# A change to a kernel

A Trainium2 kernel in Tile for eight cores. Each change is traced through the code before it is run; then its result is given, and at the end why.

## The inputs

From the reference program:

~~~python
kernel_name = 'mk_perceiver_d1_seqx_r2_924c67'
~~~

The reference program's inputs, by name, type and shape, before any split over the cores:

~~~text
x: bfloat16 [16, 128, 512]
ctx_1024: bfloat16 [16, 2048, 512]
L0_xattn_wq: bfloat16 [512, 512]
L0_xattn_bq: bfloat16 [512]
L0_xattn_wk: bfloat16 [512, 512]
L0_xattn_bk: bfloat16 [512]
L0_xattn_wv: bfloat16 [512, 512]
L0_xattn_bv: bfloat16 [512]
L0_xattn_wo: bfloat16 [512, 512]
L0_xattn_bo: bfloat16 [512]
L0_attn_ln1_scale: bfloat16 [512]
L0_attn_ln1_bias: bfloat16 [512]
L0_attn_wq: bfloat16 [512, 16, 32]
L0_attn_wk: bfloat16 [512, 16, 32]
L0_attn_wv: bfloat16 [512, 16, 32]
L0_attn_wo: bfloat16 [16, 32, 512]
L0_attn_ln2_scale: bfloat16 [512]
L0_attn_ln2_bias: bfloat16 [512]
L0_attn_w1: bfloat16 [512, 2048]
L0_attn_b1: bfloat16 [2048]
L0_attn_w2: bfloat16 [2048, 512]
L0_attn_b2: bfloat16 [512]
L0_ffn_w_gate: bfloat16 [1408, 512]
L0_ffn_w_up: bfloat16 [1408, 512]
L0_ffn_w_down: bfloat16 [512, 1408]
~~~

## The kernel

This version passes the check below.

~~~python
import concourse.bass as bass
import concourse.tile as tile
from concourse import mybir
from concourse.libnrt import PhysicalAddress
from concourse.replica_groups import get_dma_mask_from_physical, logical_to_physical_core_id
F32 = mybir.dt.float32
BF = mybir.dt.bfloat16
ALU = mybir.AluOpType
AF = mybir.ActivationFunctionType
AX = mybir.AxisListType
ET = mybir.EngineType
ALLC = ("core_a", "core_b", "hbm")
GROUPS = [list(range(8))]
NB = 2
S = 2048
SCALE = 1.0 / (32.0 ** 0.5)
C6 = (1.0 / 6.0) * (1.0 + 2.0 ** -22)
def input_shard_spec():
    return {
        "x": (ALLC, None, None),
        "ctx_1024": (ALLC, None, None),
        "L0_ffn_w_gate": (ALLC, None),
        "L0_ffn_w_up": (ALLC, None),
        "L0_ffn_w_down": (ALLC, None),
    }
def kernel(tc, ins, outs):
    nc = tc.nc
    out = outs[0]
    V, A, P, T, SY = nc.vector, nc.scalar, nc.gpsimd, nc.tensor, nc.sync
    from contextlib import ExitStack
    with ExitStack() as st:
        sb = st.enter_context(tc.sbuf_pool(name="sb", bufs=1))
        sb2 = st.enter_context(tc.sbuf_pool(name="sb2", bufs=2))
        sbc = st.enter_context(tc.sbuf_pool(name="sbc", bufs=8))
        ps_o = st.enter_context(tc.psum_pool(name="ps_o", bufs=2))
        ps_w = st.enter_context(tc.psum_pool(name="ps_w", bufs=2))
        att = ExitStack()
        ps_s = att.enter_context(tc.psum_pool(name="ps_s", bufs=1))
        sb3 = att.enter_context(tc.sbuf_pool(name="sb3", bufs=2))
        sb4 = att.enter_context(tc.sbuf_pool(name="sb4", bufs=1))
        tp = [None, None]
        ms = st.enter_context(tc.manual_schedule(engines={ET.PE, ET.Activation, ET.DVE, ET.Pool}))
        ident = sb.tile([128, 128], BF, name="ident")
        P.memset(ident[:], 1.0)
        P.affine_select(out=ident[:], in_=ident[:], compare_op=ALU.is_equal, fill=0.0, base=0,
                        pattern=[[-1, 128]], channel_multiplier=1)
        mhalf = sb.tile([128, 2], F32, name="mhalf")
        P.memset(mhalf[:], -0.5)
        nmask = sb.tile([128, 128], BF, name="nmask")
        P.memset(nmask[:], 0.0)
        P.affine_select(out=nmask[:], in_=nmask[:], compare_op=ALU.is_ge, fill=-1e30, base=0,
                        pattern=[[1, 128]], channel_multiplier=-1)
        VVt = [sb4.tile([128, 4, 16, 33], BF, name=f"VV{i}") for i in range(2)]
        for t in VVt:
            P.memset(t[:, :, :, 32:33], 1.0)
        xs = sb.tile([128, NB, 512], BF, name="xs")
        ctx_raw = []
        def load_ctx(n, split=1):
            src = ins["ctx_1024"][n // 4, :, :].rearrange("(p n) h -> p n h", n=16)
            t = sbc.tile([128, 4, 512], BF, name="ctxraw")
            w = 4 // split
            c = n % 4
            for i in range(split):
                SY.dma_start(out=t[:, i * w:(i + 1) * w, :], in_=src[:, c * 4 + i * w:c * 4 + (i + 1) * w, :])
            ctx_raw.append(t)
        def load_w(key, rr=None):
            t = sb.tile([128, 4, 512], BF, name=dict(L0_attn_wo="w_L0_xattn_wq").get(key, "w_" + key))
            ap = ins[key]
            flat = ap.rearrange(rr) if rr else ap
            SY.dma_start(out=t[:], in_=flat.rearrange("(k p) n -> p k n", p=128))
            return t
        load_ctx(0, 2)
        xsrc = ins["x"][:, :, :].rearrange("b p h -> p b h")
        A.dma_start(out=xs[:, 0, :], in_=xsrc[:, 0, :])
        rowsA = sb.tile([8, 128], BF, name="rowsA")
        rowsB = sb.tile([36, 128], BF, name="rowsB")
        r0 = 0
        OFF = {}
        for key, nr in [("L0_xattn_bk", 4), ("L0_xattn_bq", 4), ("L0_xattn_bv", 4), ("L0_attn_ln1_scale", 4),
                        ("L0_attn_ln1_bias", 4), ("L0_attn_ln2_scale", 4), ("L0_attn_ln2_bias", 4), ("L0_attn_b1", 16)]:
            OFF[key] = r0
            r0 += nr
        def load_row(eng, key, nr):
            o = OFF[key]
            dst = rowsA[o:o + nr, :] if o < 8 else rowsB[o - 8:o - 8 + nr, :]
            eng.dma_start(out=dst, in_=ins[key][:].rearrange("(g p) -> g p", p=128))
        load_row(A, "L0_xattn_bk", 4)
        load_row(A, "L0_xattn_bq", 4)
        A.dma_start(out=xs[:, 1, :], in_=xsrc[:, 1, :])
        wk = load_w("L0_xattn_wk")
        wq = load_w("L0_xattn_wq")
        wv = load_w("L0_xattn_wv")
        for n in range(1, 4):
            load_ctx(n)
        for key, nr in [("L0_xattn_bv", 4), ("L0_attn_ln1_scale", 4), ("L0_attn_ln1_bias", 4), ("L0_attn_ln2_scale", 4),
                        ("L0_attn_ln2_bias", 4), ("L0_attn_b1", 16)]:
            load_row(SY, key, nr)
        wsh = sb.tile([128, 4096], BF, name="gat")
        gsh = wsh[0:88, 0:1024].rearrange("p (j h) -> p j h", j=2)
        ush = wsh[0:88, 1024:2048].rearrange("p (j h) -> p j h", j=2)
        dsh = wsh[0:64, 2048:3456]
        SY.dma_start(out=gsh, in_=ins["L0_ffn_w_gate"][:, :].rearrange("(p j) h -> p j h", j=2))
        SY.dma_start(out=ush, in_=ins["L0_ffn_w_up"][:, :].rearrange("(p j) h -> p j h", j=2))
        SY.dma_start(out=dsh, in_=ins["L0_ffn_w_down"][:, :])
        load_ctx(4)
        load_ctx(5)
        wo = load_w("L0_xattn_wo")
        bo_b = sb.tile([128, 512], BF, name="bo_b")
        SY.dma_start(out=bo_b[:], in_=ins["L0_xattn_bo"][:].unsqueeze(0).broadcast_to([128, 512]))
        b2_b = sb.tile([128, 512], BF, name="b2_b")
        SY.dma_start(out=b2_b[:], in_=ins["L0_attn_b2"][:].unsqueeze(0).broadcast_to([128, 512]))
        aq = load_w("L0_attn_wq", "d h m -> d (h m)")
        ak = load_w("L0_attn_wk", "d h m -> d (h m)")
        av = load_w("L0_attn_wv", "d h m -> d (h m)")
        load_ctx(6)
        load_ctx(7)
        ao = load_w("L0_attn_wo", "h m d -> (h m) d")
        w1, w2 = [], []
        for c in range(4):
            t = sbc.tile([128, 4, 512], BF, name="ctxraw")
            SY.dma_start(out=t[:], in_=ins["L0_attn_w1"][:, c * 512:(c + 1) * 512].rearrange("(k p) n -> p k n", p=128))
            w1.append(t)
        for c in range(4):
            t = sbc.tile([128, 4, 512], BF, name="ctxraw")
            SY.dma_start(out=t[:], in_=ins["L0_attn_w2"][c * 512:(c + 1) * 512, :].rearrange("(k p) n -> p k n", p=128))
            w2.append(t)
        cols = sb.tile([128, 44], F32, name="cols")
        def col(key, i):
            o = OFF[key] + i
            return cols[:, o:o + 1]
        def ln_stats(src, tag):
            st6 = sb2.tile([128, 6], F32, name="st6")
            V.bn_stats(st6[:], src)
            mv = sb2.tile([128, 2], F32, name="mv")
            V.bn_aggr(mv[:], st6[:])
            return mv
        def rstd_of(mv, specs, tag):
            n = len(specs)
            ve = sb2.tile([128, n], F32, name="ve")
            for i, (m, a) in enumerate(specs):
                V.tensor_scalar(out=ve[:, i:i + 1], in0=mv[:, 1:2], scalar1=m, scalar2=a, op0=ALU.mult, op1=ALU.add)
            r = sb2.tile([128, n], F32, name="rstd")
            P.tensor_tensor(out=r[:], in0=ve[:], in1=mhalf[:, 0:n], op=ALU.pow)
            return r
        def quant_scale(src, npart, n, b=0):
            nb = n // 16
            s3 = src.rearrange("p (b k) -> p b k", k=16)
            am = sb2.tile([npart, nb], F32, name=f"q_am{b}")
            V.tensor_reduce(out=am[:], in_=s3, axis=AX.X, op=ALU.max, apply_absolute_value=True)
            sc = sb2.tile([npart, nb], F32, name=f"q_sc{b}")
            V.tensor_scalar(out=sc[:], in0=am[:], scalar1=C6, scalar2=1e-12, op0=ALU.mult, op1=ALU.max)
            inv = sb2.tile([npart, nb], F32, name=f"q_inv{b}")
            V.reciprocal(inv[:], sc[:])
            bc = lambda t: t[:].unsqueeze(2).broadcast_to([npart, nb, 16])
            return s3, bc(sc), bc(inv)
        def quant_fin(a, m, sc, dst, E):
            for _ in range(2):
                V.scalar_tensor_tensor(out=a, in0=m, scalar=6291456.0, in1=a, op0=ALU.max, op1=ALU.subtract)
            E.tensor_tensor(out=dst.rearrange("p (b k) -> p b k", k=16), in0=a.rearrange("p (b k) -> p b k", k=16), in1=sc, op=ALU.mult)
        QT, xnTs, xns = [None, None], [None, None], [None, None]
        def q_ln(b):
            mv = ln_stats(xs[:, b, :], "q")
            r = rstd_of(mv, [(1.0, 1e-5)], "q")
            xn = xns[b] = sb2.tile([128, 512], BF, name="xn")
            V.tensor_scalar(out=xn[:], in0=xs[:, b, :], scalar1=mv[:, 0:1], scalar2=r[:, 0:1], op0=ALU.subtract, op1=ALU.mult)
        def q_tr(b):
            p = ps_w.tile([128, 4, 128], BF, name="pw")
            for i in range(4):
                T.transpose(p[:, i, :], xns[b][:, i * 128:(i + 1) * 128], ident[:])
            xnTs[b] = sb2.tile([128, 4, 128], BF, name="xnT")
            V.tensor_copy(xnTs[b][:], p[:])
        def q_mm(b):
            pq = ps_w.tile([128, 4, 128], F32, name="pw")
            for g in range(4):
                for k in range(4):
                    T.matmul(pq[:, g, :], lhsT=wq[:, k, g * 128:(g + 1) * 128], rhs=xnTs[b][:, k, :], start=(k == 0), stop=(k == 3))
            QT[b] = sb.tile([128, 4, 128], BF, name=f"QT{b}")
            for g in range(4):
                V.tensor_scalar(out=QT[b][:, g, :], in0=pq[:, g, :], scalar1=col("L0_xattn_bq", g), scalar2=None, op0=ALU.add)
        KTs, VVs, cTs, Os = {}, {}, {}, [None, None]
        def pT(n, hp):
            def f():
                if hp == 0:
                    cTs[n] = sb3.tile([128, 4, 512], BF, name="ctxT")
                p = ps_w.tile([128, 2, 512], BF, name="pw")
                for hh in range(2):
                    for j in range(4):
                        T.transpose(p[:, hh, j * 128:(j + 1) * 128],
                                    ctx_raw[n][:, j, (hp * 2 + hh) * 128:(hp * 2 + hh + 1) * 128], ident[:])
                V.tensor_copy(cTs[n][:, hp * 2:hp * 2 + 2, :], p[:])
            return f
        def pK(n, g):
            def f():
                if g == 0:
                    KTs[n] = sb3.tile([128, 4, 512], BF, name="KT")
                p = ps_w.tile([128, 512], F32, name="pw")
                for k in range(4):
                    T.matmul(p[:], lhsT=wk[:, k, g * 128:(g + 1) * 128], rhs=cTs[n][:, k, :], start=(k == 0), stop=(k == 3))
                if n == 0 or g == 2:
                    V.tensor_scalar(out=KTs[n][:, g, :], in0=p[:], scalar1=col("L0_xattn_bk", g), scalar2=None, op0=ALU.add)
                else:
                    A.activation(out=KTs[n][:, g, :], in_=p[:], func=AF.Identity, bias=col("L0_xattn_bk", g))
            return f
        def pV(n, j):
            def f():
                VVs[n] = VVt[n % 2]
                p = ps_w.tile([128, 512], F32, name="pw")
                for k in range(4):
                    T.matmul(p[:], lhsT=cTs[n][:, k, j * 128:(j + 1) * 128], rhs=wv[:, k, :], start=(k == 0), stop=(k == 3))
                src = p[:].rearrange("p (h d) -> p h d", d=32)
                V.tensor_copy(VVs[n][:, j, :, 0:32], src)
            return f
        def scores(n, j):
            b = n // 4
            sps = ps_s.tile([128, 4, 512], F32, name="S")
            for g in range(4):
                for r in range(4):
                    T.matmul(sps[:, r, g * 128:(g + 1) * 128], lhsT=KTs[n][32 * r:32 * r + 32, g, j * 128:j * 128 + 128],
                             rhs=QT[b][32 * r:32 * r + 32, g, :], start=True, stop=True)
            pr = sb3.tile([128, 4, 4, 128], BF, name="Pr")
            A.activation(out=pr[:].rearrange("p r g q -> p r (g q)"), in_=sps[:], func=AF.Exp, scale=SCALE)
            return pr
        def pv(n, j, pr):
            b, kt = n // 4, (n % 4) * 4 + j
            if kt == 0:
                Os[b] = [ps_o.tile([128, 512], F32, name="Ob") for _ in range(2)]
            O = Os[b]
            for r in range(4):
                for g in range(4):
                    h = 4 * g + r
                    slot = r * 4 + g
                    o = O[slot // 8][:, (slot % 8) * 33:(slot % 8) * 33 + 33]
                    T.matmul(o, lhsT=pr[:, r, g, :], rhs=VVs[n][:, j, h, :], start=(kt == 0 and slot % 8 == 0), stop=(kt == 15),
                             skip_group_check=True)
        def heads_out(O, dst):
            d5 = dst.rearrange("p (g r d) -> p r g d", g=4, r=4)
            for bk in range(2):
                o4 = O[bk][:, 0:264].rearrange("p (s d) -> p s d", d=33)
                rl = sb2.tile([128, 8], F32, name="rl")
                V.reciprocal(rl[:], o4[:, :, 32])
                for rr in range(2):
                    V.tensor_tensor(out=d5[:, bk * 2 + rr], in0=o4[:, rr * 4:rr * 4 + 4, 0:32],
                                    in1=rl[:, rr * 4:rr * 4 + 4].unsqueeze(2).broadcast_to([128, 4, 32]), op=ALU.mult)
        wmine = sb.tile([128, 2112], BF, name="wmine")
        wall = sb.tile([128, 8, 2112], BF, name="wall")
        def ffn_weights():
            qa = sb.tile([88, 1024], F32, name="qa_w")
            qm = sb.tile([88, 1024], F32, name="qm_w")
            jobs = [(wsh[0:88, 0:1024], 88, 1024), (wsh[0:88, 1024:2048], 88, 1024),
                    (wsh[0:64, 2048:2752], 64, 704), (wsh[0:64, 2752:3456], 64, 704)]
            for i, (qd, npt, n) in enumerate(jobs):
                yield
                s3, sc, inv = quant_scale(qd, npt, n)
                a, m = qa[0:npt, 0:n], qm[0:npt, 0:n]
                a3 = a.rearrange("p (b k) -> p b k", k=16)
                P.tensor_tensor(out=a3, in0=s3, in1=inv, op=ALU.mult)
                yield
                yield
                A.activation(out=m, in_=a, func=AF.Abs, scale=4194304.0)
                P.tensor_scalar(out=m, in0=m, scalar1=6291456.0, scalar2=None, op0=ALU.max)
                P.tensor_tensor(out=a, in0=a, in1=m, op=ALU.add)
                P.tensor_tensor(out=a, in0=a, in1=m, op=ALU.subtract)
                P.tensor_tensor(out=qd.rearrange("p (b k) -> p b k", k=16), in0=a3, in1=sc, op=ALU.mult)
            yield
            for i in range(2):
                qd = wsh[0:88, i * 1024:(i + 1) * 1024]
                dst = wmine[:, i * 704:(i + 1) * 704].rearrange("p (k c j) -> p j k c", k=4, j=2)
                for j in range(2):
                    p = ps_w.tile([128, 4, 88], BF, name="pw")
                    for k in range(4):
                        T.transpose(p[:, k, :], qd[:, j * 512 + k * 128:j * 512 + (k + 1) * 128], ident[0:88, 0:88])
                    V.tensor_copy(dst[:, j], p[:])
                    yield
            yield
            yield
            dst = wmine[:, 1408:2112].rearrange("p (i d) -> p i d", d=64)
            p = ps_w.tile([128, 11, 64], BF, name="pw")
            for i in range(11):
                T.transpose(p[:, i, :], dsh[:, i * 128:(i + 1) * 128], ident[0:64, 0:64])
            V.tensor_copy(dst, p[:])
            yield
            with tc.collective(replica_groups=GROUPS, shared_outs=[wall[:]], sems=1) as cc:
                (recv,) = cc.sems
                inc = cc.remote_dma_broadcast_einops(wall[:], wmine[:], remote_sem=recv, repeat="R p f -> S p R f")
                cc.wait_inc(recv, inc, acquire=[wall[:]])
        outs_sb = sb.tile([128, NB, 512], BF, name="outs_sb")
        sbt2 = [None, None]
        ps_t = [None]
        late = [False]
        ffnA = {}
        def tail(b):
            sbt = tp[b]
            cnt = [0]
            def wt(sh, dt=F32):
                cnt[0] += 1
                if b == 0:
                    return ps_w.tile(sh, dt, name="pw")
                if cnt[0] % (4 if late[0] else 3) == 1:
                    return ps_o.tile(sh, dt, name="Ob")
                if late[0] and cnt[0] % 4 == 3:
                    return ps_w.tile(sh, dt, name="pw")
                return ps_t[0].tile(sh, dt, name="pt")
            def warm(n):
                if b == 1:
                    p = wt([128, 512])
                    for _ in range(n):
                        T.matmul(p[:], lhsT=ident[:], rhs=wo[:, 0, :], start=True, stop=True)
            def tr4(src, n=4):
                p = wt([128, n, 128], BF)
                for i in range(n):
                    T.transpose(p[:, i, :], src[:, i * 128:(i + 1) * 128], ident[:])
                return p
            def affine4(dst, p, s, o):
                for k in range(4):
                    if k < 2:
                        V.tensor_scalar(out=dst[:, k, :], in0=p[:, k, :], scalar1=col(s, k), scalar2=col(o, k), op0=ALU.mult, op1=ALU.add)
                    else:
                        A.activation(out=dst[:, k, :], in_=p[:, k, :], func=AF.Identity, scale=col(s, k), bias=col(o, k))
            def halves(dst, p):
                V.tensor_copy(dst[:, 0:2], p[:, 0:2])
                A.copy(dst[:, 2:4], p[:, 2:4])
            xb = sbt.tile([128, 512], F32, name="xb")
            P.tensor_tensor(out=xb[:], in0=xs[:, b, :], in1=bo_b[:], op=ALU.add)
            va = sbt.tile([128, 16, 33], BF, name="va")
            P.memset(va[:, :, 32:33], 1.0)
            ao_ = sbt.tile([128, 512], BF, name="ao_")
            heads_out(Os[b], ao_[:])
            warm(5)
            if b == 1:
                dm = sb2.tile([128, 1], F32, name="dm")
                A.activation(out=dm[:], in_=cols[:, 0:1], func=AF.Gelu_apprx_tanh)
            yield
            p = tr4(ao_[:])
            aoT = sbt.tile([128, 4, 128], BF, name="aoT")
            for k in range(4):
                if k < 2:
                    V.tensor_scalar(out=aoT[:, k, :], in0=p[:, k, :], scalar1=col("L0_xattn_bv", k), scalar2=None, op0=ALU.add)
                else:
                    A.activation(out=aoT[:, k, :], in_=p[:, k, :], func=AF.Identity, bias=col("L0_xattn_bv", k))
            yield
            pw = wt([128, 512])
            for k in range(4):
                T.matmul(pw[:], lhsT=aoT[:, k, :], rhs=wo[:, k, :], start=(k == 0), stop=(k == 3))
            warm(10)
            x1 = sbt.tile([128, 512], F32, name="x1")
            V.tensor_tensor(out=x1[:], in0=pw[:], in1=xb[:], op=ALU.add)
            mv = ln_stats(x1[:], "l1")
            r = rstd_of(mv, [(1.0, 1e-5), (1.0 + 1e-6, 1e-11)], "l1")
            yield
            z = sbt.tile([128, 512], BF, name="z")
            V.tensor_scalar(out=z[:], in0=x1[:], scalar1=mv[:, 0:1], scalar2=r[:, 1:2], op0=ALU.subtract, op1=ALU.mult)
            y0 = sbt.tile([128, 512], F32, name="y0")
            P.tensor_scalar(out=y0[:], in0=x1[:], scalar1=mv[:, 0:1], scalar2=r[:, 0:1], op0=ALU.subtract, op1=ALU.mult)
            base = sbt.tile([128, 512], F32, name="xb")
            P.tensor_tensor(out=base[:], in0=x1[:], in1=b2_b[:], op=ALU.add)
            yield
            p = tr4(z[:])
            zT = sbt.tile([128, 4, 128], BF, name="zT")
            affine4(zT, p, "L0_attn_ln1_scale", "L0_attn_ln1_bias")
            yield
            qk = []
            for w, nm in ((aq, "fq"), (ak, "fk")):
                pq = wt([128, 4, 128])
                for g in range(4):
                    for k in range(4):
                        T.matmul(pq[:, g, :], lhsT=w[:, k, g * 128:(g + 1) * 128], rhs=zT[:, k, :], start=(k == 0), stop=(k == 3))
                f = sbt.tile([128, 4, 128], BF, name=nm)
                V.tensor_scalar(out=f[:], in0=pq[:], scalar1=0.0, scalar2=0.001, op0=ALU.max, op1=ALU.add)
                qk.append(f)
            yield
            fq, fk = qk
            pv_ = wt([128, 512])
            for k in range(4):
                T.matmul(pv_[:], lhsT=zT[:, k, :], rhs=av[:, k, :], start=(k == 0), stop=(k == 3))
            A.copy(va[:, :, 0:32], pv_[:].rearrange("p (h d) -> p h d", d=32))
            yield
            am = sbt.tile([128, 4, 4, 128], BF, name="am")
            for rr in range(4):
                bank = wt([128, 512])
                T.matmul(bank[:].rearrange("p (g q) -> p g q", g=4), lhsT=ident[:], rhs=nmask[:].unsqueeze(1).broadcast_to([128, 4, 128]),
                         start=True, stop=False, skip_group_check=True)
                for g in range(4):
                    T.matmul(bank[:, g * 128:(g + 1) * 128], lhsT=fk[32 * rr:32 * rr + 32, g, :],
                             rhs=fq[32 * rr:32 * rr + 32, g, :], start=False, stop=True, skip_group_check=True)
                dst = am[:, rr].rearrange("p g q -> p (g q)")
                if rr % 2 == 0:
                    V.tensor_scalar(out=dst, in0=bank[:], scalar1=0.0, scalar2=None, op0=ALU.max)
                else:
                    A.activation(out=dst, in_=bank[:], func=AF.Relu)
                if rr % 2:
                    yield
            O = [wt([128, 512]) for _ in range(2)]
            for rr in range(4):
                for g in range(4):
                    slot = rr * 4 + g
                    T.matmul(O[slot // 8][:, (slot % 8) * 33:(slot % 8) * 33 + 33], lhsT=am[:, rr, g, :], rhs=va[:, 4 * g + rr, :],
                             start=True, stop=True, skip_group_check=True)
            at = sbt.tile([128, 512], BF, name="ao_")
            heads_out(O, at[:])
            warm(4)
            yield
            p = tr4(at[:])
            atT = sbt.tile([128, 4, 128], BF, name="aoT")
            halves(atT, p)
            yield
            pw = wt([128, 512])
            for k in range(4):
                T.matmul(pw[:], lhsT=atT[:, k, :], rhs=ao[:, k, :], start=(k == 0), stop=(k == 3))
            warm(10)
            xa = sbt.tile([128, 512], F32, name="xa")
            V.tensor_tensor(out=xa[:], in0=pw[:], in1=y0[:], op=ALU.add)
            mv = ln_stats(xa[:], "l2")
            r = rstd_of(mv, [(1.0, 1e-6)], "l2")
            P.tensor_tensor(out=base[:], in0=base[:], in1=xa[:], op=ALU.add)
            yield
            y = sbt.tile([128, 512], BF, name="z")
            V.tensor_scalar(out=y[:], in0=xa[:], scalar1=mv[:, 0:1], scalar2=r[:, 0:1], op0=ALU.subtract, op1=ALU.mult)
            yield
            p = tr4(y[:])
            yT = sbt.tile([128, 4, 128], BF, name="zT")
            affine4(yT, p, "L0_attn_ln2_scale", "L0_attn_ln2_bias")
            warm(2)
            yield
            u = sbt.tile([128, 16, 128], BF, name="u")
            o1 = OFF["L0_attn_b1"]
            for mq in range(4):
                pm = wt([128, 4, 128])
                for mi in range(4):
                    for k in range(4):
                        T.matmul(pm[:, mi, :], lhsT=w1[mq][:, k, mi * 128:(mi + 1) * 128], rhs=yT[:, k, :], start=(k == 0), stop=(k == 3))
                V.tensor_tensor(out=u[:, mq * 4:mq * 4 + 4, :], in0=pm[:],
                                in1=cols[:, o1 + mq * 4:o1 + mq * 4 + 4].unsqueeze(2).broadcast_to([128, 4, 128]), op=ALU.add)
                if b == 1:
                    A.activation(out=u[:, mq * 4:mq * 4 + 4, :], in_=u[:, mq * 4:mq * 4 + 4, :], func=AF.Gelu_apprx_tanh)
                yield
            if b == 0:
                A.activation(out=u[:], in_=u[:], func=AF.Gelu_apprx_tanh)
                yield
            pw = wt([128, 512])
            for m in range(16):
                T.matmul(pw[:], lhsT=u[:, m, :], rhs=w2[m // 4][:, m % 4, :], start=(m == 0), stop=(m == 15))
                if m == 7:
                    yield
            if b == 1:
                dm = sb2.tile([128, 1], F32, name="dm")
                A.activation(out=dm[:], in_=cols[:, 0:1], func=AF.Silu)
            warm(20)
            x2 = sbt.tile([128, 512], F32, name="x1")
            V.tensor_tensor(out=x2[:], in0=pw[:], in1=base[:], op=ALU.add)
            mv = ln_stats(x2[:], "l3")
            r = rstd_of(mv, [(1.0, 1e-5)], "l3")
            yield
            x3 = sbt.tile([128, 512], F32, name="xb")
            V.tensor_scalar(out=x3[:], in0=x2[:], scalar1=mv[:, 0:1], scalar2=r[:, 0:1], op0=ALU.subtract, op1=ALU.mult)
            xq = sbt.tile([128, 512], BF, name="z")
            qa = sbt.tile([128, 512], F32, name="xa")
            s3, sc, inv = quant_scale(x3[:], 128, 512, b)
            yield
            V.tensor_tensor(out=qa[:].rearrange("p (b k) -> p b k", k=16), in0=s3, in1=inv, op=ALU.mult)
            A.activation(out=x3[:], in_=qa[:], func=AF.Abs, scale=4194304.0)
            yield
            quant_fin(qa[:], x3[:], sc, xq[:], V)
            yield
            p = tr4(xq[:])
            xqT = sbt.tile([128, 4, 128], BF, name="zT")
            halves(xqT, p)
            yield
            hq = sbt.tile([128, 1408], BF, name="hq")
            hqT = sbt.tile([128, 11, 128], BF, name="hqT")
            hs = {}
            def gu_mm(rp):
                pg, pu = wt([128, 352]), wt([128, 352])
                for p, o in ((pg, 0), (pu, 704)):
                    for k in range(4):
                        T.matmul(p[:].rearrange("p (a c) -> p a c", a=2), lhsT=xqT[:, k, :],
                                 rhs=wall[:, 2 * rp:2 * rp + 2, o + k * 176:o + (k + 1) * 176], start=(k == 0), stop=(k == 3))
                return pg, pu
            def gu_s(rp, pg, pu):
                th = sbt2[b].tile([128, 352], F32, name="th")
                if b == 0:
                    A.activation(out=th[:], in_=pg[:], func=AF.Tanh, scale=0.5)
                else:
                    A.activation(out=th[:], in_=pg[:], func=AF.Silu)
                hs[rp] = (th, pg, pu)
            def gu_a(rp):
                th, pg, pu = hs[rp]
                h = sbt2[b].tile([128, 352], F32, name="h")
                if b == 0:
                    V.scalar_tensor_tensor(out=h[:], in0=th[:], scalar=1.0, in1=pg[:], op0=ALU.add, op1=ALU.mult)
                    V.scalar_tensor_tensor(out=h[:], in0=h[:], scalar=0.5, in1=pu[:], op0=ALU.mult, op1=ALU.mult)
                else:
                    V.tensor_tensor(out=h[:], in0=th[:], in1=pu[:], op=ALU.mult)
                s3, sc, inv = quant_scale(h[:], 128, 352, b)
                a = th[:]
                P.tensor_tensor(out=a.rearrange("p (b k) -> p b k", k=16), in0=s3, in1=inv, op=ALU.mult)
                hs[rp] = (a, h[:], sc)
            def gu_c(rp):
                a, m, sc = hs[rp]
                A.activation(out=m, in_=a, func=AF.Abs, scale=4194304.0)
            def gu_b(rp):
                a, m, sc = hs[rp]
                quant_fin(a, m, sc, hq[:, rp * 352:(rp + 1) * 352], P if b == 1 and rp < 3 else V)
            def gu_t(rp):
                done, new = rp * 352 // 128, (rp + 1) * 352 // 128
                p = tr4(hq[:, done * 128:new * 128], new - done)
                A.copy(hqT[:, done:new, :], p[:])
            def down(rp, pw):
                for i in range(rp * 352 // 128, (rp + 1) * 352 // 128):
                    T.matmul(pw[:], lhsT=hqT[:, i, :], rhs=wall[:, :, 1408 + i * 64:1408 + (i + 1) * 64], start=(i == 0), stop=(i == 10))
            def fin(pw):
                V.tensor_tensor(out=outs_sb[:, b, :], in0=pw[:], in1=x2[:], op=ALU.add)
            if b == 0:
                ffnA.update(mm=gu_mm, s=gu_s, a=gu_a, c=gu_c, b=gu_b, t=gu_t, down=down, fin=fin, wt=wt)
                yield "ffn"
                return
            for rp in range(3):
                gu_s(rp, *gu_mm(rp))
            g3 = gu_mm(3)
            gu_a(0)
            gu_c(0)
            for rp in range(4):
                if rp < 3:
                    gu_a(rp + 1)
                    gu_c(rp + 1)
                gu_b(rp)
                if rp == 0:
                    gu_s(3, *g3)
                if rp > 0:
                    gu_t(rp - 1)
                if rp == 1:
                    pw = wt([128, 512])
                if rp > 1:
                    down(rp - 2, pw)
            gu_t(3)
            down(2, pw)
            down(3, pw)
            fin(pw)
        def gather_out(b):
            gat = sb.tile([128, 8, 512], BF, name="gat")
            with tc.collective(replica_groups=GROUPS, shared_outs=[gat[:]], sems=1) as cc:
                (recv,) = cc.sems
                inc = cc.remote_dma_broadcast_einops(gat[:], outs_sb[:, b, :], remote_sem=recv, repeat="R p f -> S p R f")
                cc.wait_inc(recv, inc, acquire=[gat[:]])
            SY.dma_start(out=out[:, :, :].rearrange("(r b) p h -> b p r h", b=NB)[b], in_=gat[:])
        def send_out(b, gat):
            with tc.collective(replica_groups=GROUPS, shared_outs=[gat[:]], sems=1) as cc:
                (recv,) = cc.sems
                for arm in tc.SwitchCoreId([ET.Pool]):
                    rank = arm.logical % 8
                    phys = logical_to_physical_core_id(arm.logical - rank, arm.node_id_4)
                    pa = PhysicalAddress.from_phys(phys, node_id=arm.node_id_4)
                    cc.remote_dma(gat[:, rank, :], outs_sb[:, b, :], remote_sem=recv, pid=pa.pnc, routing_id=pa.rid,
                                  dma_engine_mask=get_dma_mask_from_physical(int(arm) % 128, phys))
                    if rank == 0:
                        total = sum(bin(get_dma_mask_from_physical(
                            logical_to_physical_core_id(arm.logical + r, arm.node_id_4), phys)).count("1") for r in range(8))
                        cc.wait_inc(recv, total, acquire=[gat[:]])
            SY.dma_start(out=out[:, :, :].rearrange("(r b) p h -> b p r h", b=NB)[b], in_=gat[:])
        def load_cols(rt, n, o):
            pt = ps_w.tile([128, n], BF, name="pw")
            T.transpose(pt[:], rt[:], ident[0:n, 0:n])
            V.tensor_copy(cols[:, o:o + n], pt[:])
        def warm0(n):
            p = ps_w.tile([128, 128], F32, name="pw")
            for _ in range(n):
                T.matmul(p[:], lhsT=ident[:], rhs=ident[:], start=True, stop=True)
        warm0(32)
        q_ln(0)
        pT(0, 0)()
        pT(0, 1)()
        load_cols(rowsA, 8, 0)
        q_tr(0)
        q_ln(1)
        warm0(8)
        for g in range(4):
            pK(0, g)()
        q_mm(0)
        fw = ffn_weights()
        tA = None
        def ta(m=1):
            for _ in range(m):
                if tA is not None:
                    next(tA, None)
        for n in range(7):
            nk = [[], [0], [1], [2, 3]]
            for j in range(4):
                pr = scores(n, j)
                pV(n, j)()
                if j == 0:
                    pT(n + 1, 0)()
                    pT(n + 1, 1)()
                ta()
                for g in nk[j]:
                    pK(n + 1, g)()
                if n == 6:
                    pV(7, j)()
                if n < 4:
                    next(fw, None)
                if n == 1 and j == 0:
                    load_cols(rowsB, 36, 8)
                if n == 2 and j == 0:
                    q_tr(1)
                if n == 2 and j == 1:
                    q_mm(1)
                pv(n, j, pr)
                ta()
            if n == 3:
                for _ in fw:
                    pass
                tp[0] = st.enter_context(tc.sbuf_pool(name="tpA", bufs=1, side="right"))
                sbt2[0] = st.enter_context(tc.sbuf_pool(name="tpA2", bufs=2, side="right"))
                tA = tail(0)
                next(tA)
        print("left", sum(1 for _ in tA))
        F = ffnA
        for j in range(4):
            pr = scores(7, j)
            if j > 0:
                F["c"](j - 1)
            F["s"](j, *F["mm"](j))
            if j > 0:
                F["b"](j - 1)
            F["a"](j)
            if j > 1:
                F["t"](j - 2)
            pv(7, j, pr)
        att.close()
        tp[1] = st.enter_context(tc.sbuf_pool(name="tpB", bufs=1, reuse_waits="tile"))
        sbt2[1] = st.enter_context(tc.sbuf_pool(name="tpB2", bufs=3, reuse_waits="tile"))
        ps_t[0] = st.enter_context(tc.psum_pool(name="ps_t", bufs=4, reuse_waits="tile"))
        tB = tail(1)
        gatB = tp[1].tile([128, 8, 512], BF, name="gatB")
        P.memset(gatB[:], 0.0)
        F["c"](3)
        next(tB)
        F["t"](2)
        next(tB)
        next(tB)
        F["b"](3)
        next(tB)
        next(tB)
        F["t"](3)
        pwA = F["wt"]([128, 512])
        for rp in range(4):
            F["down"](rp, pwA)
        next(tB)
        F["fin"](pwA)
        gather_out(0)
        late[0] = True
        for _ in tB:
            pass
        send_out(1, gatB)
~~~

## The check

Each version is built for the chip and then run in the instruction-level simulator with its race detector on. The run must end, and the outputs must be finite and agree with the reference within bounds. A version can fail by a data race, a semaphore race, a deadlock, NaN or inf, wrong values, a read of memory that it has not written, or a refusal by the build. The simulator fills memory that was never written with NaN and refuses most reads of bytes that still belong to an earlier tile. Tile gives a tile its slot at its first write; tiles of one tag take their slots in the order in which the code first writes them, while other ready work may be reordered; a deadlock over slots is found when the kernel is built.

## Change 1, to the kernel above

~~~diff
--- before.py
+++ after.py
@@ -153,6 +153,19 @@
             V.reciprocal(inv[:], sc[:])
             bc = lambda t: t[:].unsqueeze(2).broadcast_to([npart, nb, 16])
             return s3, bc(sc), bc(inv)
+        def quant_scales(srcs, npart, n, b):
+            nb = n // 16
+            s3 = [x.rearrange("p (b k) -> p b k", k=16) for x in srcs]
+            mk = lambda nm: [sb2.tile([npart, nb], F32, name=f"{nm}{b}{i}") for i in range(len(srcs))]
+            am, sc, inv = mk("q_am"), mk("q_sc"), mk("q_inv")
+            for x, a in zip(s3, am):
+                V.tensor_reduce(out=a[:], in_=x, axis=AX.X, op=ALU.max, apply_absolute_value=True)
+            for a, c in zip(am, sc):
+                V.tensor_scalar(out=c[:], in0=a[:], scalar1=C6, scalar2=1e-12, op0=ALU.mult, op1=ALU.max)
+            for c, v in zip(sc, inv):
+                V.reciprocal(v[:], c[:])
+            bc = lambda t: t[:].unsqueeze(2).broadcast_to([npart, nb, 16])
+            return [(x, bc(c), bc(v)) for x, c, v in zip(s3, sc, inv)]
         def quant_fin(a, m, sc, dst, E):
             for _ in range(2):
                 V.scalar_tensor_tensor(out=a, in0=m, scalar=6291456.0, in1=a, op0=ALU.max, op1=ALU.subtract)
@@ -291,10 +304,13 @@
         def tail(b):
             sbt = tp[b]
             cnt = [0]
+            only = [False]
             def wt(sh, dt=F32):
                 cnt[0] += 1
                 if b == 0:
                     return ps_w.tile(sh, dt, name="pw")
+                if only[0]:
+                    return ps_o.tile(sh, dt, name="Ob")
                 if cnt[0] % (4 if late[0] else 3) == 1:
                     return ps_o.tile(sh, dt, name="Ob")
                 if late[0] and cnt[0] % 4 == 3:
@@ -310,15 +326,21 @@
                 for i in range(n):
                     T.transpose(p[:, i, :], src[:, i * 128:(i + 1) * 128], ident[:])
                 return p
-            def affine4(dst, p, s, o):
+            def tr_pair(src):
+                if b == 0:
+                    p = tr4(src)
+                    return p[:, 0:2, :], p[:, 2:4, :]
+                return tr4(src[:, 0:256], 2)[:], tr4(src[:, 256:512], 2)[:]
+            def affine4(dst, ps, s, o):
                 for k in range(4):
+                    p = ps[k // 2][:, k % 2, :]
                     if k < 2:
-                        V.tensor_scalar(out=dst[:, k, :], in0=p[:, k, :], scalar1=col(s, k), scalar2=col(o, k), op0=ALU.mult, op1=ALU.add)
+                        V.tensor_scalar(out=dst[:, k, :], in0=p, scalar1=col(s, k), scalar2=col(o, k), op0=ALU.mult, op1=ALU.add)
                     else:
-                        A.activation(out=dst[:, k, :], in_=p[:, k, :], func=AF.Identity, scale=col(s, k), bias=col(o, k))
-            def halves(dst, p):
-                V.tensor_copy(dst[:, 0:2], p[:, 0:2])
-                A.copy(dst[:, 2:4], p[:, 2:4])
+                        A.activation(out=dst[:, k, :], in_=p, func=AF.Identity, scale=col(s, k), bias=col(o, k))
+            def halves(dst, ps):
+                V.tensor_copy(dst[:, 0:2], ps[0])
+                A.copy(dst[:, 2:4], ps[1])
             xb = sbt.tile([128, 512], F32, name="xb")
             P.tensor_tensor(out=xb[:], in0=xs[:, b, :], in1=bo_b[:], op=ALU.add)
             va = sbt.tile([128, 16, 33], BF, name="va")
@@ -332,11 +354,8 @@
             yield
             p = tr4(ao_[:])
             aoT = sbt.tile([128, 4, 128], BF, name="aoT")
-            for k in range(4):
-                if k < 2:
-                    V.tensor_scalar(out=aoT[:, k, :], in0=p[:, k, :], scalar1=col("L0_xattn_bv", k), scalar2=None, op0=ALU.add)
-                else:
-                    A.activation(out=aoT[:, k, :], in_=p[:, k, :], func=AF.Identity, bias=col("L0_xattn_bv", k))
+            obv = OFF["L0_xattn_bv"]
+            V.tensor_tensor(out=aoT[:], in0=p[:], in1=cols[:, obv:obv + 4].unsqueeze(2).broadcast_to([128, 4, 128]), op=ALU.add)
             yield
             pw = wt([128, 512])
             for k in range(4):
@@ -354,9 +373,16 @@
             base = sbt.tile([128, 512], F32, name="xb")
             P.tensor_tensor(out=base[:], in0=x1[:], in1=b2_b[:], op=ALU.add)
             yield
-            p = tr4(z[:])
+            only[0] = True
+            p = tr_pair(z[:])
             zT = sbt.tile([128, 4, 128], BF, name="zT")
             affine4(zT, p, "L0_attn_ln1_scale", "L0_attn_ln1_bias")
+            def mask_bank():
+                bank = ps_t[0].tile([128, 512], F32, name="pt") if b == 1 else wt([128, 512])
+                T.matmul(bank[:].rearrange("p (g q) -> p g q", g=4), lhsT=ident[:], rhs=nmask[:].unsqueeze(1).broadcast_to([128, 4, 128]),
+                         start=True, stop=False, skip_group_check=True)
+                return bank
+            banks = [mask_bank() for _ in range(4)] if b == 1 else None
             yield
             qk = []
             for w, nm in ((aq, "fq"), (ak, "fk")):
@@ -376,9 +402,7 @@
             yield
             am = sbt.tile([128, 4, 4, 128], BF, name="am")
             for rr in range(4):
-                bank = wt([128, 512])
-                T.matmul(bank[:].rearrange("p (g q) -> p g q", g=4), lhsT=ident[:], rhs=nmask[:].unsqueeze(1).broadcast_to([128, 4, 128]),
-                         start=True, stop=False, skip_group_check=True)
+                bank = banks[rr] if b == 1 else mask_bank()
                 for g in range(4):
                     T.matmul(bank[:, g * 128:(g + 1) * 128], lhsT=fk[32 * rr:32 * rr + 32, g, :],
                              rhs=fq[32 * rr:32 * rr + 32, g, :], start=False, stop=True, skip_group_check=True)
@@ -389,6 +413,7 @@
                     A.activation(out=dst, in_=bank[:], func=AF.Relu)
                 if rr % 2:
                     yield
+            only[0] = False
             O = [wt([128, 512]) for _ in range(2)]
             for rr in range(4):
                 for g in range(4):
@@ -399,7 +424,7 @@
             heads_out(O, at[:])
             warm(4)
             yield
-            p = tr4(at[:])
+            p = tr_pair(at[:])
             atT = sbt.tile([128, 4, 128], BF, name="aoT")
             halves(atT, p)
             yield
@@ -416,7 +441,7 @@
             y = sbt.tile([128, 512], BF, name="z")
             V.tensor_scalar(out=y[:], in0=xa[:], scalar1=mv[:, 0:1], scalar2=r[:, 0:1], op0=ALU.subtract, op1=ALU.mult)
             yield
-            p = tr4(y[:])
+            p = tr_pair(y[:])
             yT = sbt.tile([128, 4, 128], BF, name="zT")
             affine4(yT, p, "L0_attn_ln2_scale", "L0_attn_ln2_bias")
             warm(2)
@@ -444,7 +469,7 @@
             if b == 1:
                 dm = sb2.tile([128, 1], F32, name="dm")
                 A.activation(out=dm[:], in_=cols[:, 0:1], func=AF.Silu)
-            warm(20)
+            warm(28)
             x2 = sbt.tile([128, 512], F32, name="x1")
             V.tensor_tensor(out=x2[:], in0=pw[:], in1=base[:], op=ALU.add)
             mv = ln_stats(x2[:], "l3")
@@ -456,12 +481,20 @@
             qa = sbt.tile([128, 512], F32, name="xa")
             s3, sc, inv = quant_scale(x3[:], 128, 512, b)
             yield
-            V.tensor_tensor(out=qa[:].rearrange("p (b k) -> p b k", k=16), in0=s3, in1=inv, op=ALU.mult)
-            A.activation(out=x3[:], in_=qa[:], func=AF.Abs, scale=4194304.0)
-            yield
-            quant_fin(qa[:], x3[:], sc, xq[:], V)
-            yield
-            p = tr4(xq[:])
+            qa3 = qa[:].rearrange("p (b k) -> p b k", k=16)
+            hv = [(0, 512)] if b == 0 else [(0, 256), (256, 512)]
+            for lo, hi in hv:
+                V.tensor_tensor(out=qa3[:, lo // 16:hi // 16], in0=s3[:, lo // 16:hi // 16], in1=inv[:, lo // 16:hi // 16], op=ALU.mult)
+                A.activation(out=x3[:, lo:hi], in_=qa[:, lo:hi], func=AF.Abs, scale=4194304.0)
+            yield
+            for _ in range(2):
+                for lo, hi in hv:
+                    V.scalar_tensor_tensor(out=qa[:, lo:hi], in0=x3[:, lo:hi], scalar=6291456.0, in1=qa[:, lo:hi], op0=ALU.max, op1=ALU.subtract)
+            for lo, hi in hv:
+                V.tensor_tensor(out=xq[:, lo:hi].rearrange("p (b k) -> p b k", k=16), in0=qa3[:, lo // 16:hi // 16],
+                                in1=sc[:, lo // 16:hi // 16], op=ALU.mult)
+            yield
+            p = tr_pair(xq[:])
             xqT = sbt.tile([128, 4, 128], BF, name="zT")
             halves(xqT, p)
             yield
@@ -503,7 +536,7 @@
             def gu_t(rp):
                 done, new = rp * 352 // 128, (rp + 1) * 352 // 128
                 p = tr4(hq[:, done * 128:new * 128], new - done)
-                A.copy(hqT[:, done:new, :], p[:])
+                (V.tensor_copy if b == 0 else A.copy)(hqT[:, done:new, :], p[:])
             def down(rp, pw):
                 for i in range(rp * 352 // 128, (rp + 1) * 352 // 128):
                     T.matmul(pw[:], lhsT=hqT[:, i, :], rhs=wall[:, :, 1408 + i * 64:1408 + (i + 1) * 64], start=(i == 0), stop=(i == 10))
@@ -513,25 +546,42 @@
                 ffnA.update(mm=gu_mm, s=gu_s, a=gu_a, c=gu_c, b=gu_b, t=gu_t, down=down, fin=fin, wt=wt)
                 yield "ffn"
                 return
-            for rp in range(3):
+            for rp in range(4):
                 gu_s(rp, *gu_mm(rp))
-            g3 = gu_mm(3)
-            gu_a(0)
-            gu_c(0)
-            for rp in range(4):
-                if rp < 3:
-                    gu_a(rp + 1)
-                    gu_c(rp + 1)
-                gu_b(rp)
-                if rp == 0:
-                    gu_s(3, *g3)
-                if rp > 0:
-                    gu_t(rp - 1)
-                if rp == 1:
-                    pw = wt([128, 512])
-                if rp > 1:
-                    down(rp - 2, pw)
+            def pair_a(rps):
+                hh = {}
+                for rp in rps:
+                    th, pg, pu = hs[rp]
+                    hh[rp] = sbt2[b].tile([128, 352], F32, name="h")
+                    V.tensor_tensor(out=hh[rp][:], in0=th[:], in1=pu[:], op=ALU.mult)
+                qs = quant_scales([hh[rp][:] for rp in rps], 128, 352, b)
+                for rp, (s3, sc, inv) in zip(rps, qs):
+                    th = hs[rp][0]
+                    P.tensor_tensor(out=th[:].rearrange("p (b k) -> p b k", k=16), in0=s3, in1=inv, op=ALU.mult)
+                    A.activation(out=hh[rp][:], in_=th[:], func=AF.Abs, scale=4194304.0)
+                    hs[rp] = (th[:], hh[rp][:], sc)
+            def pair_b(rps, Es):
+                for _ in range(2):
+                    for rp in rps:
+                        a, m, sc = hs[rp]
+                        V.scalar_tensor_tensor(out=a, in0=m, scalar=6291456.0, in1=a, op0=ALU.max, op1=ALU.subtract)
+                for rp, E in zip(rps, Es):
+                    a, m, sc = hs[rp]
+                    E.tensor_tensor(out=hq[:, rp * 352:(rp + 1) * 352].rearrange("p (b k) -> p b k", k=16),
+                                    in0=a.rearrange("p (b k) -> p b k", k=16), in1=sc, op=ALU.mult)
+            pair_a([0, 1])
+            pair_a([2, 3])
+            pair_b([0, 1], [V, P])
+            pair_b([2, 3], [P, V])
+            gu_t(0)
+            pw = wt([128, 512])
+            warm(2)
+            gu_t(1)
+            down(0, pw)
+            warm(2)
+            down(1, pw)
             gu_t(3)
+            gu_t(2)
             down(2, pw)
             down(3, pw)
             fin(pw)
@@ -542,6 +592,7 @@
                 inc = cc.remote_dma_broadcast_einops(gat[:], outs_sb[:, b, :], remote_sem=recv, repeat="R p f -> S p R f")
                 cc.wait_inc(recv, inc, acquire=[gat[:]])
             SY.dma_start(out=out[:, :, :].rearrange("(r b) p h -> b p r h", b=NB)[b], in_=gat[:])
+            return gat
         def send_out(b, gat):
             with tc.collective(replica_groups=GROUPS, shared_outs=[gat[:]], sems=1) as cc:
                 (recv,) = cc.sems
@@ -615,38 +666,41 @@
         F = ffnA
         for j in range(4):
             pr = scores(7, j)
+            if j > 1:
+                F["t"](j - 2)
+            F["s"](j, *F["mm"](j))
             if j > 0:
                 F["c"](j - 1)
-            F["s"](j, *F["mm"](j))
+            if j < 3:
+                F["a"](j)
             if j > 0:
                 F["b"](j - 1)
-            F["a"](j)
-            if j > 1:
-                F["t"](j - 2)
             pv(7, j, pr)
         att.close()
         tp[1] = st.enter_context(tc.sbuf_pool(name="tpB", bufs=1, reuse_waits="tile"))
-        sbt2[1] = st.enter_context(tc.sbuf_pool(name="tpB2", bufs=3, reuse_waits="tile"))
+        sbt2[1] = st.enter_context(tc.sbuf_pool(name="tpB2", bufs=4, reuse_waits="tile"))
         ps_t[0] = st.enter_context(tc.psum_pool(name="ps_t", bufs=4, reuse_waits="tile"))
         tB = tail(1)
-        gatB = tp[1].tile([128, 8, 512], BF, name="gatB")
-        P.memset(gatB[:], 0.0)
-        F["c"](3)
+        next(tB)
+        F["a"](3)
         next(tB)
         F["t"](2)
+        F["c"](3)
         next(tB)
         next(tB)
         F["b"](3)
         next(tB)
         next(tB)
         F["t"](3)
+        for _ in range(6):
+            next(tB)
         pwA = F["wt"]([128, 512])
         for rp in range(4):
             F["down"](rp, pwA)
         next(tB)
         F["fin"](pwA)
-        gather_out(0)
+        gat = gather_out(0)
         late[0] = True
         for _ in tB:
             pass
-        send_out(1, gatB)
+        send_out(1, gat)
~~~

### Trace

1. Hunks in order.
- `quant_scales`: new `sb2` tags `q_am10/11`, `q_sc10/11`, `q_inv10/11`, 22 fp32 each.
- `only`, `wt`: while set, tail 1 draws every `wt` tile from `ps_o`.
- `tr_pair`, `affine4`, `halves`: two transpose tiles for b=1, two views of one tile for b=0.
- `aoT`: one V add replaces V/A adds.
- `mask_bank`: four `pt` banks are masked early for b=1.
- `warm(28)`; the x3 quantization is split in column halves for b=1.
- `gu_t`: V copy for b=0.
- End of tail 1: `pair_a`/`pair_b`; all four `gu_mm` come first.
- `gather_out` returns `gat`; `send_out(1, gat)` reuses it and `gatB` goes.
- n=7 loop and the code after it: `F` calls reordered; tpB2 `bufs` goes 3 to 4.

2. `quant_scales`. `pair_a` runs twice, so each new tag is written twice in `bufs=2`. The scales of both pairs live until `pair_b`, which fits two slots exactly. The names are distinct from `q_sc1`, used by `quant_scale(x3[:], 128, 512, b)`. Each stage reads what the previous V loop wrote.

3. Operands. `aoT` adds a bf16 PSUM tile [128,4,128] and `cols[:, 8:12]` broadcast from SBUF: one PSUM input, output in SBUF, legal on VectorE. `cols` 8 to 43 come from `load_cols(rowsB, 36, 8)` at n=1, before any tail. For b=0, `p[:, 0:2, :]` then `[:, k % 2, :]` gives blocks 0,1,2,3. For b=1, columns 0:256 and 256:512 give the same. Every Pool operand in `pair_a`/`pair_b` (`th`, `h`, `inv`, `hq`, `sc`) is in SBUF.

4. n=7 loop, `pw` has two slots. j=0: `mm(0)` takes both, `a(0)` reads both on V. j=1: `mm(1)`, then c(0), a(1), b(0). j=2: `t(0)` takes a slot, its V copy frees it; `mm(2)` takes two. Does `t(0)` have its data? It needs `hq` 0:256; b(0) wrote 0:352 at j=1. j=3: `t(1)` needs 256:640; b(1) at j=2 wrote up to 704. `mm(3)` then keeps both slots, because `a(3)` is postponed. Nothing in the loop after that takes `pw`.
`th` has two slots: `s(2)` needs th(0), last used by b(0) at j=1; `s(3)` needs th(1), last used by b(1) at j=2. `h(3)` needs h(1), likewise finished.

5. After the loop: `next(tB)` first. Does it need `pw`? Its `warm(5)` has cnt 1, so it takes `Ob`, whose earlier holder `Os[1]` is read by `heads_out` on V earlier in code. Next `F["a"](3)` frees both `pw`. `t(2)` follows `a(3)`; it needs `hq` 640:1024, with b(2) reaching 1056. Then c(3), b(3), t(3) in order. The six nexts are numbers 7 to 12 and take no `pw`; number 13 only computes `y`, so `pwA` lives safely to `fin`.

6. PSUM banks: `ps_o` 2, `ps_w` 2, `ps_t` 4 make 8. Tail 1 up to the masks: cnt 1 Ob, 2 pt (aoT), 3 pt (pw), 4 Ob (warm), 5 and 6 Ob (`tr_pair` under `only`). The masks are pt tiles 3 to 6: tile 5 takes the slot read by the `aoT` add, tile 6 the slot read by the `x1` add, both on V earlier. While four masks occupy all `pt`, can anything else ask for `pt`? `qk` is cnt 7, 8 and `pv_` cnt 9, all Ob under `only`; each finds a predecessor consumed by V or A. Banks 0 to 3 are read in the `rr` loop before `only[0] = False`. Then `O` is cnt 10 (Ob) and 11 (pt, slot of rr=0). No cycle.

7. Mask accumulation. The mask matmul has `start=True` over all 512 columns; later matmuls have `start=False`. The Trainium skill's PSUM page says a `first_mm` matmul clears bits only in its own bank and quadrants. The matmuls between go to Ob, `pw` or other pt banks, so the mask's bits stay set and the later products add.

8. Late phase, cnt%4: 1 Ob, 3 pw, else pt. After number 12 cnt is 16. `tr_pair(y)` 17 Ob, 18 pt; `warm(2)` 19 pw; `pm` 20 to 23; output 24 pt; `warm(28)` 25 Ob; `tr_pair(xq)` 26 pt, 27 pw. `gu_mm`: pg at 28, 30, 32, 34, all pt; pu at 29 Ob, 31 pw, 33 Ob, 35 pw. Every pu waits for `pair_a`, but two Ob and two pw hold exactly four. Slot for 35 was 27's, read by `halves` on A already. Then `gu_t(0)` 36 pt, `pw` 37 Ob (pu(0) read), warm 38 pt, `gu_t(1)` 39 pw, warm 40 pt, `gu_t(3)` 41 takes the other Ob (pu(2) read), `gu_t(2)` 42 pt. `pw` keeps its bank until `fin`.

9. `gu_t(3)` before `gu_t(2)`: columns 1024:1408 and 640:1024, both written by `pair_b([2, 3], [P, V])`. `down(2)` starts after both; `start` is at i=0, `stop` at i=10. Four `th` and four `h` fit `bufs=4`; each `h` is read by `pair_b`.

10. Split quantization: 256/16 = 16 blocks, slices 0:16 and 16:32. Each half gets product, Abs, two max-subtract passes, scale. Same arithmetic.

11. Space in tail 1, bytes per partition: `sb` 92472, `sbc` 32768, `sb2` about 6568 + 1056, right side 29216 + 5632 = 34848, tpB 29216, tpB2 4×2816 = 11264. Total 208192 against about 212,800; rounding 88 to 96 adds 96. The old version carried 8192 for `gatB` and 2816 less in tpB2, so this is smaller.

12. `gat` reuse. Could a peer's batch 1 write hit `gat` while the SY store of batch 0 still reads it? Locally Tile orders the second collective's write of `shared_outs=[gat[:]]` after that store. Across cores, the collective has ready signals for which peers wait, declared over `shared_outs`. The batch 0 collective already depends on them: `gat` overlays `wsh`, which local transposes read. The internals of `tc.collective` are not printed; on the declared interface the signal follows the store. No cycle: the store waits only for batch 0 arrivals, sent before batch 1. On rank 0's core every row `gat[:, rank, :]` is rewritten by some core, self included, and on the others the batch 0 broadcast has already written all of `gat`, so dropping the memset leaves nothing unwritten.

13. Weighing: slots, accumulation, data order and space all close. Riskiest is the remote write into reused `gat`, closed by `tc.collective(... shared_outs=[gat[:]] ...)` with `acquire=[gat[:]]`. Second is the postponed `F["a"](3)`, closed by its place before `F["t"](2)`. The forecast is that the version will pass.

Verdict before the run: it passes the check (chance of passing: 78 in 100).

### Result

The version passed the check.

## Why change 1 passed

A near version deadlocked:

~~~text
concourse.bass_interp.DeadlockException: Deadlock detected!
Tile Ob_2683 (needed by I-2684, InstMatmult from kernel.py::396) is waiting for a slot of tag 'Ob' (without tag= or offset=, a tile's tag is its name) of pool 'ps_o' (bufs=2); all of that tag's slots are held by Ob_2632, Ob_2638.
If the tiles on a line above must be live at the same time, raise bufs= for their tag or give some of them another tag.
Core 0, ins I-2685, InstMatmult from kernel.py::396 deadlocked waiting for instruction I-2684, InstMatmult from kernel.py::396 to start in instruction I-2685
[cut]
~~~

From that version to this one:

~~~diff
--- before.py
+++ after.py
@@ -305,8 +305,11 @@
             sbt = tp[b]
             cnt = [0]
+            only = [False]
             def wt(sh, dt=F32):
                 cnt[0] += 1
                 if b == 0:
                     return ps_w.tile(sh, dt, name="pw")
+                if only[0]:
+                    return ps_o.tile(sh, dt, name="Ob")
                 if cnt[0] % (4 if late[0] else 3) == 1:
                     return ps_o.tile(sh, dt, name="Ob")
@@ -371,9 +374,10 @@
             P.tensor_tensor(out=base[:], in0=x1[:], in1=b2_b[:], op=ALU.add)
             yield
+            only[0] = True
             p = tr_pair(z[:])
             zT = sbt.tile([128, 4, 128], BF, name="zT")
             affine4(zT, p, "L0_attn_ln1_scale", "L0_attn_ln1_bias")
             def mask_bank():
-                bank = wt([128, 512])
+                bank = ps_t[0].tile([128, 512], F32, name="pt") if b == 1 else wt([128, 512])
                 T.matmul(bank[:].rearrange("p (g q) -> p g q", g=4), lhsT=ident[:], rhs=nmask[:].unsqueeze(1).broadcast_to([128, 4, 128]),
                          start=True, stop=False, skip_group_check=True)
@@ -410,4 +414,5 @@
                 if rr % 2:
                     yield
+            only[0] = False
             O = [wt([128, 512]) for _ in range(2)]
             for rr in range(4):
~~~

The easiest place to break is tail 1's early masks. `banks = [mask_bank() for _ in range(4)] if b == 1 else None` opens four PSUM tiles that are read only in the `rr` loop, after the `qk` and `pv_` matmuls. The message and the pool declarations give the rule: a tag has `bufs` slots, and `ps_o` has two.

In the near version the masks went through `wt`, where counts with `cnt % 3 == 1` go to Ob. The masks are counts 7 to 10, so masks 7 and 10 took both Ob slots. `qk` (11, 12) got pt, but `pv_` (13) needed Ob. The masks' last products and reads stand after it in code, so neither slot could be freed. The message shows this: Ob_2683 waits, and Ob_2632 and Ob_2638 hold the tag. The message names tiles, not variables, but its line 396 is the `pv_` matmul, which the hunk headers put at line 400 here, four lines lower. Tiles 2632 and 2638 are three tile-and-matmul pairs apart, as masks 7 and 10 are.

Here `ps_t[0].tile([128, 512], F32, name="pt") if b == 1` puts the masks in exactly four pt slots. `only[0] = True` keeps `tr_pair`, `qk` and `pv_` (5 to 9) on Ob, where 7, 8 and 9 follow tiles read by V or A. `only[0] = False` comes after the last `rr` read, so `O[1]` (11) takes rr=0's freed pt slot.

The trace in hindsight. The forecast was right. Step 6 decided it: four masks fill pt while tail 1's counts 7 to 9 go to Ob, with no cycle. One detail of step 9 is false: of the columns 640:1024 that `gu_t(2)` reads, 640:704 belong to rp=1 and are written by `pair_b([0, 1], [V, P])`, not by `pair_b([2, 3], [P, V])`. That call stands earlier in code, so the step's conclusion holds. The recounts agree: `O` is counts 10 and 11, cnt is 16 after next number 12, the four pu tiles are 29, 31, 33 and 35, and the space total is 208192 bytes.

Step 12 rested on the unprinted internals of `tc.collective`; it inferred that peers' batch 1 writes into `gat` wait for the batch 0 store. The passing run, with the race detector on, settles that doubt for the simulator. Behaviour on a chip is not run.

To carry over. When PSUM tiles are opened earlier so that they stay live across other matmuls, count by tag which slots they hold and which tag each intervening allocation draws, since under `manual_schedule` two held tiles in a `bufs=2` tag block the next request for good if the release of each needs an instruction written after that request on the same listed engine.
